# A change to a kernel

A Trainium2 kernel in raw Bass. Each change is traced through the code before it is run; then its result is given, and at the end why.

## The inputs

From the reference program:

~~~python
kernel_name = 'mk_gnn_preln_d4_gnn_r8_d6eeb2'
~~~

The reference program's inputs, by name, type and shape:

~~~text
x: float32 [1250, 512]
src: int32 [21250]
dst: int32 [21250]
edge_attr_128: float32 [21250, 128]
edge_weight: float32 [21250]
edge_weight1: float32 [21250, 1]
L0_gnn_W_self: float32 [512, 512]
L0_gnn_W_neigh: float32 [512, 512]
L0_gnn_bias: float32 [512]
L0_gnn_gamma: float32 [512]
L0_gnn_beta: float32 [512]
L1_gnn_W1: float32 [512, 256]
L1_gnn_b1: float32 [256]
L1_gnn_W2: float32 [256, 512]
L1_gnn_b2: float32 [512]
L2_gnn_W1: float32 [512, 640]
L2_gnn_b1: float32 [512]
L2_gnn_W2: float32 [512, 512]
L2_gnn_b2: float32 [512]
L2_gnn_W_ih: float32 [1536, 512]
L2_gnn_W_hh: float32 [1536, 512]
L2_gnn_b_ih: float32 [1536]
L2_gnn_b_hh: float32 [1536]
L2_gnn_gamma: float32 [512]
L2_gnn_beta: float32 [512]
L2_gnn_run_mean: float32 [512]
L2_gnn_run_var: float32 [512]
L3_gnn_W: float32 [512, 512]
L3_gnn_b: float32 [512]
~~~

## The kernel

This version passes the check below. Parts that the changes do not touch are left out, as marked.

~~~python
from contextlib import ExitStack
import numpy as np
import concourse.bass as bass
from concourse import mybir
F32 = mybir.dt.float32
I32 = mybir.dt.int32
F32R = mybir.dt.float32r
BF16 = mybir.dt.bfloat16
ALU = mybir.AluOpType
ACT = mybir.ActivationFunctionType
AX_X = mybir.AxisListType.X
P = 128
N = 1250
E = 21250
D = 512
DH = 256
DE = 128
NT = -(-N // P)
KT = D // P
# ... lines 20 to 22 left out
COL = 8
J = -(-(JV + 1) // COL) * COL
PAIR = 2 * P
CELLS = NT * NT
# ... lines 27 to 31 left out
AW = CELLS * P
SPARE = 2
EW = DE + 4
LN_EPS = 1e-5
BN_EPS = 1e-5
GROUP = 8
TURN = 8
# ... lines 39 to 43 left out
def build_gnn(nc, x_in, src_in, dst_in, attr_in, w_in, w1_in, w_self, w_neigh, b0, gamma0, beta0,
              w1_1, b1_1, w2_1, b2_1, w1_2, b1_2, w2_2, b2_2, w_ih, w_hh, b_ih, b_hh,
              gamma2, beta2, mean2, var2, w_3, b_3, out):
    cell_rows = nc.dram_tensor("cell_rows", (P * (CELL_CHUNKS + SPARE), 4), F32, kind="Internal").ap()
    dst_rows = nc.dram_tensor("dst_rows", (P * (DST_CHUNKS + SPARE), EW), F32, kind="Internal").ap()
    p_rows = nc.dram_tensor("p_rows", (NT * P, D), F32, kind="Internal").ap()
    stored_blocks = ["w1h", "hh0", "hh1", "hh2", "w3"]
# ... lines 51 to 57 stand in the diff
    with ExitStack() as ctx:
        def sb(name, shape, dt=F32):
            return ctx.enter_context(nc.sbuf_tensor(name, shape, dt))
        def sem(name):
            return ctx.enter_context(nc.semaphore(name))
        def sb_under(name, shape, dt):
            with nc.sbuf_tensor(name, shape, dt) as tensor:
# ... lines 65 to 71 left out
        arena = sb("arena", [P, 2 * AW + 3 * NT * D])
        adj = arena[:, 0:2 * AW]
        matrices = arena[:, 0:3 * AW].rearrange("p (m f) -> p m f", m=3)
        nodes = arena[:, 2 * AW:].rearrange("p (a t d) -> p a t d", a=3, t=NT)
        xs = nodes[:, 0]
        h = nodes[:, 1]
        g = arena[:, 2 * AW + 2 * NT * D:]
        ws = sb("ws", [P, 2, KT, D])
        high = sb_under("high", [P, 4, D], F32R)
        tiles = sb("tiles", [P, 4, D])
        vec = sb("vec", [P, 3, D])
# ... lines 83 to 89 left out
        ones = sb("ones", [P, 1])
        stats = sb("stats", [P, 6])
        mv = sb("mv", [P, NT, 2])
        rstd = sb("rstd", [P, NT])
        one_mv = sb("one_mv", [P, 2])
        one_rstd = sb("one_rstd", [P, 1])
        deg = sb("deg", [P, 2 * NT])
        invc = sb("invc", [P, NT])
        dinv = sb("dinv", [P, NT])
        dmask = sb("dmask", [P, NT])
# ... lines 100 to 104 left out
        cring = tiles[:, 3, 0:COL * 4].rearrange("p (c w) -> p c w", c=COL)
        pb = [ctx.enter_context(nc.psum_tensor(f"pb{n}", [P, 512], F32)) for n in range(8)]
        adj3 = adj.rearrange("p (m c d) -> p m c d", m=2, c=CELLS)
# ... lines 108 to 110 left out
        THIRD = J // 3
# ... lines 112 to 116 left out
        assert 2 * SW + B1 * THIRD <= 2 * AW and B2 * J <= B1 * THIRD
        xf = xs.rearrange("p t d -> p (t d)")
# ... lines 119 to 145 left out
        assert GROUP * P + GROUP // 2 * 3 * P <= arena.shape[1] - 3 * AW
        spare = arena[:, 3 * AW:]
        ohs = spare[:, 0:GROUP * P].rearrange("p (c s) -> p c s", c=GROUP)
        ohd_a = spare[:, GROUP * P:(GROUP + 12) * P].rearrange("p (c m d) -> p c m d", c=4, m=3)
        ohd_b = tiles[:].rearrange("p b f -> p (b f)")[:, 0:12 * P].rearrange("p (c m d) -> p c m d", c=4, m=3)
        deg_parts = spare[:, 0:2 * NT * P].rearrange("p (m t d) -> p m t d", m=2, t=NT)
        def ohd(k, n):
            return ohd_a[:, k:k + n] if k < 4 else ohd_b[:, k - 4:k - 4 + n]
        hf = h.rearrange("p t d -> p (t d)")
        w2_raw = hf[:, 0:KT * D].rearrange("p (k f) -> p k f", k=KT)
        m_out = hf[:, KT * D:2 * KT * D].rearrange("p (k f) -> p k f", k=KT)
        b2_wide = hf[:, 2 * KT * D:2 * KT * D + D].rearrange("p (k f) -> p k f", k=KT)
        c_out = hf[:, 2 * KT * D + D:2 * KT * D + 2 * D]
# ... lines 159 to 167 stand in the diff
        a1 = tiles[:, 2, :].rearrange("p (b f) -> p b f", b=2)
        a1T = tiles[:, 3, :].rearrange("p (b k n) -> p b k n", b=2, k=2)
        y1 = tiles[:, 0:2]
        w1_sb = ws[:, 1].rearrange("p k f -> p (k f)")[:, 0:KT * DH].rearrange("p (k f) -> p k f", k=KT)
        w2_sb = ws[:, 1].rearrange("p k f -> p (k f)")[:, KT * DH:KT * DH + 2 * D].rearrange("p (k f) -> p k f", k=2)
        r2 = g.rearrange("p (t f) -> p t f", t=NT)
        gru_w = adj[:, low.shape[1]:low.shape[1] + 6 * KT * D].rearrange("p (b k f) -> p b k f", b=6, k=KT)
# ... lines 175 to 189 left out
        hgT = [tiles[:, 1], rows[:, 4]]
        r2T = [tiles[:, 0], rows[:, 5]]
# ... lines 192 to 200 left out
        loaded = sem("loaded")
# ... lines 202 to 208 left out
        step = sem("step")
# ... lines 210 to 216 left out
        for_act, act_read = sem("for_act"), sem("act_read")
        for_dve, dve_read = sem("for_dve"), sem("dve_read")
# ... lines 219 to 228 left out
        block_done, block_added = sem("block_done"), sem("block_added")
        adj3_stored = [sem(f"adj3_stored{k}") for k in range(4)]
        adj3_loaded = [sem(f"adj3_loaded{k}") for k in range(2)]
        deg_ready = sem("deg_ready")
        w2_loaded, m_stored = sem("w2_loaded"), sem("m_stored")
        b2_loaded, b2_ready = sem("b2_loaded"), sem("b2_ready")
        xe_loaded = [sem(f"xe_loaded{k}") for k in range(NT)]
# ... lines 236 to 242 stand in the diff
        p_loaded, w3_loaded = sem("p_loaded"), sem("w3_loaded")
        h_ready = sem("h_ready")
        w_loaded = sem("w_loaded")
        p_stored = [sem(f"p_stored{k}") for k in range(2)]
        g_ready = sem("g_ready")
        g_landed = [sem(f"g_landed{k}") for k in range(GROUP)]
# ... lines 249 to 254 left out
        b1_loaded = sem("b1_loaded")
        w1e_loaded = sem("w1e_loaded")
        vec2_loaded = sem("vec2_loaded")
        gate_in, gate_out = sem("gate_in"), sem("gate_out")
        x_done = sem("x_done")
        stored = sem("stored")
# ... lines 261 to 273 stand in the diff
        act_jobs += h1_jobs + [("a1T", t) for t in range(NT)]
        act_jobs += [("h2T", t) for t in range(NT)]
        act_jobs += [(kind, t) for t in range(NT) for kind in ("r2T", "hgT")]
        act_jobs += [("agg3T", t) for t in range(NT)]
        A = numbered(act_jobs)
        dve_jobs = ["prefix1", "prefix2", "tables"] + [("ys", t) for t in range(NT)]
        def sums_then(a, y):
            order = [(a, 0), (a, 1)]
# ... lines 282 to 295 stand in the diff
        wj = {b: A[("w", b, KT - 1 if b else 4)] + 1 for b in range(len(blocks))}
        raw_src = {"w1h": w1_2, "ih0": w_ih, "ih1": w_ih, "ih2": w_ih, "hh0": w_hh, "hh1": w_hh,
                   "hh2": w_hh, "w3": w_3, "self": w_self, "neigh": w_neigh}
        def act_bank(job):
            return pb[A[job] % 4]
        def dve_bank(job):
            return pb[4 + V[job] % 4]
# ... lines 303 to 305 left out
        def store_weights(sp, n):
            sp.wait_ge(act_read, wj[n])
            if n == 0:
                sp.dma_start(w1e_dram, tiles[:, 0]).then_inc(wt_stored[0], 16)
            sp.dma_start(wt_dram[blocks[n][0]], ws[:, n % 2].rearrange("p k f -> p (k f)")).then_inc(wt_stored[n % 2], 16)
        @block.sync
        def _(sp):
# ... lines 313 to 330 left out
            for n, (name, third) in enumerate(blocks):
                if n >= 2:
                    sp.wait_ge(for_act, wj[n - 2])
# ... lines 334 to 342 left out
                if blocks[n - 2][0][0:2] == "ih":
                    gate = blocks[n - 2][1]
                    sp.wait_ge(act_read, A[("c", gate)] + 1)
# ... lines 346 to 348 left out
            for k, v in enumerate((b0, gamma0, beta0)):
                sp.dma_start(vec[:, k], v.rearrange("(a f) -> a f", a=1).to_broadcast([P, D])).then_inc(vec_loaded, 16)
            sp.wait_ge(sorted_all, 1)
            sp.wait_ge(x_free, 1)
            for t in range(NT):
                n = P if t + 1 < NT else LAST
# ... lines 355 to 369 stand in the diff
                         cell_rows.rearrange("(p c) w -> p (c w)", p=P)[:, 0:CELL_CHUNKS * 4]).then_inc(cells_loaded, 16)
            edge_v = attr_in[0:JV * P, :].rearrange("(p j) f -> p j f", j=JV)
# ... lines 372 to 387 stand in the diff
            for t in range(NT - 1):
                if t == 0:
                    sp.wait_ge(adj3_stored[0], 16)
                sp.dma_start(xs[:, t], x_in[t * P:(t + 1) * P, :]).then_inc(loaded, 16)
            sp.dma_start(xs[0:LAST, NT - 1], x_in[(NT - 1) * P:N, :]).then_inc(loaded, 16)
            turns = J // COL
# ... lines 394 to 410 left out
            sp.wait_ge(for_dve, V[("y0", NT - 1)] + 1)
            sp.dma_start(ws[:, 0].rearrange("p k f -> p (k f)"), wt_dram["w1h"]).then_inc(p_loaded, 16)
            sp.wait_ge(for_dve, V[("a1", NT - 1)] + 1)
            sp.dma_start(b1_v, b1_2.rearrange("(a f) -> a f", a=1).to_broadcast([P, D])).then_inc(b1_loaded, 16)
            for v, row in ((bx_v, b_ih[0:D]), (by_v, b_ih[D:2 * D]), (bz_v, b_ih[2 * D:3 * D]),
                           (bw_v, b_hh[2 * D:3 * D]), (sc_v, gamma2), (sh_v, beta2)):
                sp.dma_start(v, row.rearrange("(a f) -> a f", a=1).to_broadcast([P, D])).then_inc(vec2_loaded, 16)
# ... lines 418 to 420 left out
            sp.wait_ge(h_ready, 2 * NT)
            sp.dma_start(vec[:, 0], b_hh[0:D].rearrange("(a f) -> a f", a=1).to_broadcast([P, D])).then_inc(vec2_loaded, 16)
            sp.dma_start(vec[:, 1], b_hh[D:2 * D].rearrange("(a f) -> a f", a=1).to_broadcast([P, D])).then_inc(vec2_loaded, 16)
            for t in range(NT):
                sp.wait_ge(dve_read, V[("p2", t)] + 1)
                sp.dma_start(p_rows[t * P:(t + 1) * P, :], tiles[:, 2 + t % 2]).then_inc(p_stored[t % 2], 16)
# ... lines 427 to 442 left out
            sp.dma_start(vec[:, 0], mean2.rearrange("(a f) -> a f", a=1).to_broadcast([P, D])).then_inc(vec2_loaded, 16)
            sp.dma_start(vec[:, 1], var2.rearrange("(a f) -> a f", a=1).to_broadcast([P, D])).then_inc(vec2_loaded, 16)
            sp.dma_start(vec[:, 2], b_3.rearrange("(a f) -> a f", a=1).to_broadcast([P, D])).then_inc(vec_loaded, 16)
            sp.dma_start(ws[:, 1].rearrange("p k f -> p (k f)"), wt_dram["w3"]).then_inc(w3_loaded, 16)
# ... lines 447 to 455 left out
            for t in range(NT):
                n = P if t + 1 < NT else LAST
                sp.wait_ge(x_done, t + 1)
                sp.dma_start(out[t * P:t * P + n, :], xs[0:n, t]).then_inc(stored, 16)
            sp.wait_ge(stored, 16 * NT)
        @block.gpsimd
        def _(pool):
# ... lines 463 to 483 left out
            nc.gpsimd.memset(ones[:], 1.0).then_inc(const_ready, 1)
# ... lines 485 to 487 left out
            nc.gpsimd.tensor_copy(b2_wide, b2_col.unsqueeze(2).to_broadcast([P, KT, P])).then_inc(b2_ready, 1)
# ... lines 489 to 501 left out
            for part in range(3):
                pool.wait_ge(order_ready[0], part + 1)
                first = part * (THIRD // COL)
                if part == 0:
                    cell_turn(0)
                    first = 1
# ... lines 508 to 510 left out
            def weights_turn(i):
                for q in range(TURN):
# ... lines 513 to 515 left out
                    nc.gpsimd.tensor_tensor(hot[:, :, 1:3], hot[:, :, 0:1].to_broadcast([P, 2, 2, P]),
                                            cellm[:, bass.ds(2 * TURN * i + 2 * q, 2), 2:4].unsqueeze(3).to_broadcast([P, 2, 2, P]),
                                            ALU.mult).then_inc(weighted, 1)
# ... lines 519 to 543 left out
            pool.wait_ge(h_ready, 2 * NT)
# ... lines 545 to 562 left out
        def _(act):
            def copy_job(job, dst, src=None):
                act.wait_ge(for_act, A[job] + 1)
                b = act_bank(job)
                nc.scalar.copy(dst, b[:, 0:src] if src else b[:]).then_inc(act_read, 1)
            for n in range(len(blocks)):
# ... lines 569 to 571 left out
                elif m >= 0:
                    act.wait_ge(for_act, A[("c", blocks[m][1])] + 1)
                for k in range(KT):
                    copy_job(("w", n, k), ws[:, n % 2, k])
                if n == 0:
                    copy_job(("w", 0, 4), tiles[:, 0])
                if blocks[n][0][0:2] == "ih":
# ... lines 579 to 581 left out
                    for k in range(KT):
                        copy_job(("m", gate, k), m_out[:, k])
                    copy_job(("c", gate), c_out)
            def flat(t4):
                return t4.rearrange("p k n -> p (k n)")
            def one_hot_sources():
                def turn(i):
                    for q in range(TURN):
                        at_least(act, block_done, TURN * i + q - 3)
                        for k in (2 * q, 2 * q + 1):
                            ins = nc.scalar.activation(ohs[:, k % GROUP], iota1[:], ACT.Abs,
                                                       bias=cellm[:, bass.ds(2 * TURN * i + k, 1), 0:1].rearrange("p a w -> p (a w)"))
                        ins.then_inc(src_distance, 1)
                        act.wait_ge(src_distance, TURN * i + q + 1)
                        two = ohs[:, 2 * (q % 4):2 * (q % 4) + 2].rearrange("p c s -> p (c s)")
                        nc.scalar.activation(two, two, ACT.Relu, bias=1.0, scale=-1.0).then_inc(src_hot, 1)
# ... lines 598 to 600 left out
            def root(job, ap):
                act.wait_ge(square_ready, ROOT[job] + 1)
                nc.scalar.activation(ap, ap, ACT.Sqrt).then_inc(root_ready, 1)
            act.wait_ge(wt_stored[0], 32)
            root(("he", 0), one_rstd[:])
            root(("he", 1), one_rstd[:])
            for t in range(NT):
                if t >= 2:
                    act.wait_ge(for_dve, V[("ys", t - 2)] + 1)
# ... lines 610 to 646 stand in the diff
                                        ).then_inc(vec_loaded, 16)
                    nc.scalar.dma_start(vec[:, 1], b2_1.rearrange("(a f) -> a f", a=1).to_broadcast([P, D])
                                        ).then_inc(vec_loaded, 16)
                if kind == "g1":
                    act.wait_ge(for_act, A[("g1", t)] + 1)
                    nc.scalar.activation(g1[:, t], act_bank(("g1", t))[:, 0:DH], ACT.Copy,
                                         scale=dinv[:, t:t + 1]).then_inc(act_read, 1)
                else:
                    if t >= 2:
                        act.wait_ge(for_act, A[("g1", t - 2)] + 1)
                    copy_job(("h1T", t), flat(hT[:, t % 2]))
            def turned1(t):
                if t >= 2:
                    act.wait_ge(for_dve, V[("y1", t - 2)] + 1)
                copy_job(("a1T", t), flat(a1T[:, t % 2]), DH)
            turned1(0)
            for t in range(NT):
                if t + 1 < NT:
                    turned1(t + 1)
                if t < NT - 1:
                    root(("n1", t), one_rstd[:])
                    root(("h2", t), one_rstd[:])
            act.wait_ge(for_dve, V[("a1", NT - 1)] + 1)
            for t in range(NT):
                if t >= 2:
                    act.wait_ge(for_dve, V[("p2", t - 2)] + 1)
                copy_job(("h2T", t), flat(h2T[:, t % 2]))
                if t == 0:
                    root(("n1", NT - 1), one_rstd[:])
                if t == 2:
                    root(("h2", NT - 1), one_rstd[:])
# ... lines 678 to 681 left out
            def relu(c, k):
                act.wait_ge(msg_added, c + 1)
                at_least(act, summed, c - 3)
                nc.scalar.activation(high[:, k % 4], rows[:, k % GROUP], ACT.Relu).then_inc(high_ready, 1)
            def hot(c, k):
                act.wait_ge(turned, c + 1)
                nc.scalar.activation(hot_far[:, k % 2], iota1[:], ACT.Abs, bias=erow[:, k % GROUP, DE + 1:DE + 2]).then_inc(hot_distance, 1)
                at_least(act, summed, c - 3)
                act.wait_ge(hot_distance, c + 1)
                nc.scalar.activation(hot_dst[:, k % 4], hot_far[:, k % 2], ACT.Relu, bias=1.0, scale=-1.0).then_inc(hot_ready, 1)
# ... lines 692 to 708 left out
            def copies(t):
                if t >= 2:
                    act.wait_ge(for_dve, V[("in", t - 2)] + 1)
                copy_job(("r2T", t), r2T[t % 2])
                copy_job(("hgT", t), hgT[t % 2])
            def high_matrix(t):
                act.wait_ge(adj3_loaded[t % 2], 16 * (t // 2 + 1))
                if t >= 2:
                    act.wait_ge(for_dve, V[("agg3", t - 2)] + 1)
                nc.scalar.copy(a3[:, t % 2, 0], adj_part3[:, t % 2]).then_inc(high3, 1)
            def high_rows(k):
                act.wait_ge(h_ready, 2 * NT + k + 1)
                nc.scalar.copy(h3[:, 0, k], h[:, k]).then_inc(high3, 1)
            copies(0)
            for t in range(NT):
# ... lines 724 to 728 left out
                if t == NT - 1:
                    act.wait_ge(for_dve, V[("in", t)] + 1)
# ... lines 731 to 741 left out
            def turned3(t):
                if t >= 2:
                    act.wait_ge(for_dve, V[("y3", t - 2)] + 1)
# ... lines 745 to 751 left out
        def _(pe):
            def to_act(job):
                at_least(pe, act_read, A[job] - 3)
                return act_bank(job)
            def to_dve(job):
                at_least(pe, dve_read, V[job] - 3)
                return dve_bank(job)
            def turn_tile(job, tile):
                b = to_act(job)
                k = tile.shape[-1] // P
                for q in range(k):
                    ins = nc.tensor.transpose(b[:, q * P:(q + 1) * P], tile[:, q * P:(q + 1) * P], ident[:])
                ins.then_inc(for_act, 1)
            def sort_products(job, cols):
                b = to_dve(job)
                nc.tensor.matmul(b[:, 0:cols], tri, ptot[:, 0:cols], start=True, stop=True)
                nc.tensor.matmul(b[:, 128:128 + cols], onesq, ptot[:, 0:cols], start=True, stop=True).then_inc(for_dve, 1)
            def linear(job, parts, wide):
                b, done = (to_dve(job), for_dve) if job in V else (to_act(job), for_act)
                n = sum(x.shape[1] for x, _ in parts)
                m = 0
                for x, w in parts:
                    for k in range(x.shape[1]):
                        ins = nc.tensor.matmul(b[:, 0:wide], x[:, k], w[:, k], start=m == 0, stop=m == n - 1)
                        m += 1
                ins.then_inc(done, 1)
            def turn_weights(n):
                pe.wait_ge(raw_loaded[n % 2], 16 * (n // 2 + 1))
                for k in range(5 if n == 0 else KT):
                    b = to_act(("w", n, k))
                    f = (k * P) % 640
                    for o in range(KT):
                        ins = nc.tensor.transpose(b[:, o * P:(o + 1) * P], wst[:, n % 2, o, f:f + P], ident[:])
                    ins.then_inc(for_act, 1)
# ... lines 786 to 788 left out
            for n in range(len(blocks)):
# ... lines 790 to 793 left out
                if blocks[n][0][0:2] == "ih":
# ... lines 795 to 797 left out
                    pe.wait_ge(act_read, wj[n])
                    for k in range(KT + 1):
                        job = ("m", gate, k) if k < KT else ("c", gate)
                        b = to_act(job)
                        for o in range(KT):
                            left = w2_raw[:, o, k * P:(k + 1) * P] if k < KT else b2_wide[:, o]
                            ins = nc.tensor.matmul(b[:], left, ws[:, n % 2, o], start=o == 0, stop=o == KT - 1)
                        ins.then_inc(for_act, 1)
            pe.wait_ge(sorted_all, 1)
            b = to_dve("tables")
            nc.tensor.matmul(b[0:1, 0:P], tabf[:, 0:1], ident[:], start=True, stop=True)
            nc.tensor.matmul(b[0:1, P:2 * P], tabf[:, 1:2], ident[:], start=True, stop=True)
            nc.tensor.matmul(b[0:1, 2 * P:3 * P], tabf[:, 2:3], ident[:], start=True, stop=True).then_inc(for_dve, 1)
            def build_blocks():
                def turn(i):
                    for q in range(TURN):
# ... lines 814 to 817 left out
                        for k in range(2):
                            ins = nc.tensor.matmul(pb[place][:, 0:3 * P], ohs[:, 2 * place + k],
                                                   ohd(2 * place + k, 1).rearrange("p a m d -> p (a m d)"), start=k == 0, stop=k == 1)
                        ins.then_inc(block_done, 1)
                turn(0)
                with pe.Fori(1, CELL_PAIRS // TURN) as i:
                    turn(i)
            pe.wait_ge(he_ready, 1)
            turn_tile(("hsT", 0), he[:, 0])
            for t in range(NT):
                if t + 1 < NT:
                    pe.wait_ge(he_ready, t + 2)
# ... lines 830 to 835 stand in the diff
            def sum_neighbours(job, blocks_of, rows_of, wide):
                b = to_dve(job)
                for s in range(NT):
                    ins = nc.tensor.matmul(b[:, 0:wide], blocks_of[:, s], rows_of[:, s, 0:wide],
# ... lines 840 to 876 stand in the diff
                turn_tile(("h1T", t), h[:, t])
                if t:
                    pe.wait_ge(act_read, A[("h1T", t - 1)] + 1)
                    linear(("g1", t - 1), [(hT[:, (t - 1) % 2], w1_sb)], DH)
            pe.wait_ge(act_read, A[("h1T", NT - 1)] + 1)
            linear(("g1", NT - 1), [(hT[:, (NT - 1) % 2], w1_sb)], DH)
            pe.wait_ge(act_read, A[("g1", NT - 1)] + 1)
            for t in range(NT):
                sum_neighbours(("x1", t), matrix(1, t), g1, DH)
            pe.wait_ge(x1_ready, NT)
            sum_neighbours(("a1", 0), matrix(1, 0), x1, DH)
            sum_neighbours(("a1", 1), matrix(1, 1), x1, DH)
            def turn1(t):
                pe.wait_ge(dve_read, V[("a1", t)] + 1)
                turn_tile(("a1T", t), a1[:, t % 2])
            turn1(0)
            for t in range(NT):
                if t + 2 < NT:
                    sum_neighbours(("a1", t + 2), matrix(1, t + 2), x1, DH)
                if t + 1 < NT:
                    turn1(t + 1)
                pe.wait_ge(act_read, A[("a1T", t)] + 1)
                linear(("y1", t), [(a1T[:, t % 2], w2_sb)], D)
            pe.wait_ge(p_loaded, 16)
            for t in range(NT):
                pe.wait_ge(h_ready, NT + t + 1)
                turn_tile(("h2T", t), h[:, t])
                if t:
                    pe.wait_ge(act_read, A[("h2T", t - 1)] + 1)
                    linear(("p2", t - 1), [(h2T[:, (t - 1) % 2], ws[:, 0])], D)
            pe.wait_ge(act_read, A[("h2T", NT - 1)] + 1)
            linear(("p2", NT - 1), [(h2T[:, (NT - 1) % 2], ws[:, 0])], D)
            pe.wait_ge(w1e_loaded, 16)
            pe.wait_ge(dve_read, V[("p2", NT - 1)] + 1)
# ... lines 911 to 955 left out
            for t in range(NT):
                if t + 1 < NT:
                    turns2(t + 1)
                pe.wait_ge(act_read, A[("hgT", t)] + 1)
# ... lines 960 to 965 left out
            def sum_neighbours3(t):
                b = to_dve(("agg3", t))
                pe.wait_ge(low3, A_LOW3[t])
                for k in range(NT):
                    if t == 0:
                        pe.wait_ge(low3, k + 2)
                    for left, right in ((0, 0), (0, 1), (1, 0)):
                        ins = nc.tensor.matmul(b[:], a3[:, t % 2, left, k], h3[:, right, k], start=k == 0 and left + right == 0,
                                               stop=k == NT - 1 and left == 1)
                ins.then_inc(for_dve, 1)
            def turn3(t):
                pe.wait_ge(dve_read, V[("agg3", t)] + 1)
# ... lines 978 to 981 left out
            for t in range(NT):
# ... lines 983 to 986 left out
                pe.wait_ge(act_read, A[("agg3T", t)] + 1)
                linear(("y3", t), [(hT[:, t % 2], ws[:, 1])], D)
        @block.vector
        def _(dve):
            chain = [0]
            def link(ins):
                chain[0] += 1
                ins.then_inc(step, 1)
                dve.wait_ge(step, chain[0])
            vts, vtt, vstt = nc.vector.tensor_scalar, nc.vector.tensor_tensor, nc.vector.scalar_tensor_tensor
# ... lines 997 to 1016 left out
            def places(buckets, bucket_of, chunks, job, idx, tab_cols, width, ready):
# ... lines 1018 to 1025 left out
                vtt(ptot[:, 1:buckets], pcum[:, 1:buckets], pcum[:, 0:buckets - 1],
                    ALU.subtract).then_inc(totals_ready, 1)
                b = dve_bank(job)
                dve.wait_ge(for_dve, V[job] + 1)
                link(vts(cnts[:, 0:buckets], b[:, 128:128 + buckets], float(PAIR - 1), None, ALU.add))
                link(nc.vector.tensor_copy(cnti[:, 0:buckets], cnts[:, 0:buckets]))
                link(vts(cnti[:, 0:buckets], cnti[:, 0:buckets], 8, None, ALU.arith_shift_right))
# ... lines 1033 to 1035 left out
                link(vtt(offs[:, 0:buckets], endp[:, 0:buckets], nsup[:, 0:buckets], ALU.subtract))
                link(vts(offs[:, 0:buckets], offs[:, 0:buckets], float(PAIR), None, ALU.mult))
                link(nc.vector.memset(offs[:, buckets - 1:buckets], float(chunks * P)))
                link(vtt(offs[:, 0:buckets], offs[:, 0:buckets], b[:, 0:buckets], ALU.add))
                link(vtt(offs[:, 0:buckets], offs[:, 0:buckets], pcum[:, 0:buckets], ALU.subtract))
                link(vtt(offs[:, 0:buckets], offs[:, 0:buckets], ptot[:, 0:buckets], ALU.add))
                ins = vts(offs[:, 0:buckets], offs[:, 0:buckets], -1.0, None, ALU.add)
                ins.then_inc(dve_read, 1)
                dve.wait_ge(dve_read, V[job] + 1)
                for lo in range(0, J, width):
                    c = slice(lo, lo + width)
                    part = sel[:, 0:buckets * width].rearrange("p (b j) -> p b j", b=buckets)
                    for q in range(buckets):
                        ins = vstt(part[:, q], csb[:, q, c], offs[:, q:q + 1], ohb[:, q, c], ALU.add, ALU.mult)
                    link(ins)
                    link(nc.vector.tensor_reduce(sum_a[:, c], part.rearrange("p b j -> p j b"), AX_X, ALU.add))
                    link(nc.vector.tensor_copy(t_i[:, c], sum_a[:, c]))
                    link(vts(t_j[:, c], t_i[:, c], 7, None, ALU.arith_shift_right))
                    link(vts(t_i[:, c], t_i[:, c], P - 1, None, ALU.bitwise_and))
                    link(nc.vector.tensor_copy(sum_a[:, c], t_i[:, c]))
                    link(nc.vector.tensor_copy(sum_b[:, c], t_j[:, c]))
                    link(vstt(sum_a[:, c], sum_a[:, c], float(chunks + SPARE), sum_b[:, c], ALU.mult, ALU.add))
                    nc.vector.tensor_copy(idx[:, c], sum_a[:, c]).then_inc(ready, 1)
                for n, col in enumerate(tab_cols):
                    link(vts(cmp_t[:, 0:buckets - 1], endp[:, 0:buckets - 1], pidx[:, n:n + 1], None, ALU.is_le))
                    link(nc.vector.tensor_reduce(tabf[:, col:col + 1], cmp_t[:, 0:buckets - 1], AX_X, ALU.add))
            places(B1, cell_b, CELL_CHUNKS, "prefix1", idx1, [0, 1], THIRD, order_ready[0])
            link(vts(tabf[:, 0:2], tabf[:, 0:2], float(CELLS - 1), float(P), ALU.min, ALU.mult))
            places(B2, dt_b, DST_CHUNKS, "prefix2", idx2, [2], J, order_ready[1])
            vts(tabf[:, 2:3], tabf[:, 2:3], float(NT - 1), float(D), ALU.min, ALU.mult).then_inc(sorted_all, 1)
            nc.vector.memset(xs[:, NT - 1], 0.0).then_inc(x_free, 1)
            nc.vector.memset(adj[:, 6 * D:], 0.0)
            b = dve_bank("tables")
            dve.wait_ge(for_dve, V["tables"] + 1)
            link(nc.vector.tensor_copy(cell_at, b[0:1, 0:CELL_PAIRS]))
            nc.vector.tensor_copy(dst_at, b[0:1, 2 * P:2 * P + DST_PAIRS]).then_inc(dve_read, 1)
            dve.wait_ge(dve_read, V["tables"] + 1)
            def inverse_root(job, ap, square):
                square.then_inc(square_ready, 1)
                dve.wait_ge(root_ready, ROOT[job] + 1)
                link(nc.vector.reciprocal(ap, ap))
            def layernorm(job, dst, src):
                link(nc.vector.bn_stats(stats[:], src))
# ... lines 1079 to 1089 stand in the diff
                dve.wait_ge(dve_read, V[job] + 1)
            dve.wait_ge(vec_loaded, 48)
            def norm0(t):
                if t >= 4:
                    dve.wait_ge(he_stored[t % 4], 16 * (t // 4))
                    dve.wait_ge(for_act, A[("hsT", t - 4)] + 1)
                dve.wait_ge(xe_loaded[t], 16)
                layernorm(("he", t), he[:, t % 4], xs[:, t])
                vts(he[:, t % 4], he[:, t % 4], 0.0, None, ALU.max).then_inc(he_ready, 1)
            norm0(0)
            norm0(1)
            for t in range(NT):
# ... lines 1102 to 1105 left out
                read(("ys", t), lambda b: vtt(ye[:, t % 2], b[:], vec[:, 0], ALU.add))
            dve.wait_ge(for_act, A[("hsT", NT - 1)] + 1)
            dve.wait_ge(m_stored, 16 * 6)
            for k in range(4):
                dve.wait_ge(he_stored[k], 16 * ((NT + 3 - k) // 4))
# ... lines 1111 to 1113 left out
            link(nc.vector.memset(arena[:, 2 * AW:3 * AW], 0.0))
            def hots(i, q):
                n = TURN * i + q
                at_least(dve, block_done, n - 3)
                vtt(ohd(2 * (q % 4), 2)[:, :, 0], iota1[:].unsqueeze(1).to_broadcast([P, 2, P]),
                    cellm[:, bass.ds(2 * TURN * i + 2 * q, 2), 1:2].to_broadcast([P, 2, P]), ALU.is_equal).then_inc(dst_hot, 1)
# ... lines 1120 to 1131 left out
            dve.wait_ge(cells_loaded, 16)
            dve.wait_ge(wt_stored[0], 32)
            turns = CELL_PAIRS // TURN
            for q in range(3):
                hots(0, q)
            turn(0, False)
            with dve.Fori(1, turns - 1) as i:
# ... lines 1139 to 1186 stand in the diff
                read(("x1", t), lambda b: vtt(x, b[:, 0:DH], g1[:, t], ALU.add))
                link(vstt(x, x, dinv[:, t:t + 1], vec[:, 0, 0:DH], ALU.mult, ALU.add))
                vts(x, x, 0.0, dinv[:, t:t + 1], ALU.max, ALU.mult).then_inc(x1_ready, 1)
            dve.wait_ge(x1_ready, NT)
            def sum1(t):
                if t >= 2:
                    dve.wait_ge(for_act, A[("a1T", t - 2)] + 1)
                read(("a1", t), lambda b: vtt(a1[:, t % 2], b[:, 0:DH], x1[:, t], ALU.add))
            sum1(0)
            sum1(1)
            for t in range(NT):
# ... lines 1198 to 1200 left out
                read(("y1", t), lambda b: vstt(y, b[:], dinv[:, t:t + 1], vec[:, 1], ALU.mult, ALU.add))
                link(nc.vector.tensor_tensor_reduce(h[:, t], y, y, 1.0, 0.0, ALU.mult, ALU.add, one_rstd[:]))
                inverse_root(("n1", t), one_rstd[:], vts(one_rstd[:], one_rstd[:], 1e-24, None, ALU.max))
                link(vstt(xs[:, t], y, one_rstd[:], xs[:, t], ALU.mult, ALU.add))
                layernorm(("h2", t), h[:, t], xs[:, t])
                vts(h[:, t], h[:, t], 0.0, None, ALU.max).then_inc(h_ready, 1)
            dve.wait_ge(b1_loaded, 16)
            for t in range(NT):
                if t >= 2:
                    dve.wait_ge(p_stored[t % 2], 16 * (t // 2))
                read(("p2", t), lambda b: vtt(tiles[:, 2 + t % 2], b[:], b1_v, ALU.add))
            dve.wait_ge(vec2_loaded, 16 * 11)
            link(vtt(bx_v, bx_v, vec[:, 0], ALU.add))
            vtt(by_v, by_v, vec[:, 1], ALU.add).then_inc(vec_folded, 1)
# ... lines 1215 to 1219 left out
            def low(i, k):
                dve.wait_ge(high_ready, GROUP * i + k + 1)
                vstt(low_part[:, k % 4], rows[:, k], 0.0, high[:, k % 4].bitcast(F32), ALU.max, ALU.subtract).then_inc(msg_ready, 1)
# ... lines 1223 to 1229 left out
            def turn(i, first, last):
# ... lines 1231 to 1252 left out
            def low_matrix(t):
                dve.wait_ge(high3, A_LOW3[t])
                vtt(a3[:, t % 2, 1], adj_part3[:, t % 2], a3[:, t % 2, 0].bitcast(F32), ALU.subtract).then_inc(low3, 1)
            def low_rows(k):
                dve.wait_ge(high3, k + 2)
                vtt(h3[:, 1, k], h[:, k], h3[:, 0, k].bitcast(F32), ALU.subtract).then_inc(low3, 1)
            for t in range(NT):
# ... lines 1260 to 1287 left out
                vts(h[:, t], h[:, t], 0.0, None, ALU.max).then_inc(h_ready, 1)
            dve.wait_ge(vec_loaded, 96)
            def sum3(t):
                if t >= 2:
                    dve.wait_ge(for_act, A[("agg3T", t - 2)] + 1)
# ... lines 1293 to 1299 left out
            for t in range(NT):
# ... lines 1301 to 1305 left out
                vtt(xs[:, t], xs[:, t], vec[:, 2], ALU.add).then_inc(x_done, 1)
# ... lines 1307 to 1325 left out
~~~

## The check

Each version is built for the chip and then run in the instruction-level simulator with its race detector on. The run must end, and the outputs must be finite and agree with the reference within bounds. A version can fail by a data race, a semaphore race, a deadlock, NaN or inf, wrong values, a read of memory that it has not written, or a refusal by the build. The simulator fills memory that was never written with NaN and refuses most reads of bytes that still belong to an earlier tile.

## Change 1, to the kernel above

~~~diff
--- before.py
+++ after.py
@@ -51,7 +51,7 @@
     wt_names = stored_blocks + ["m0", "m1", "m2"]
     wt_dram = {n: nc.dram_tensor("wt_" + n, (P, KT * D), F32, kind="Internal").ap() for n in wt_names}
     c_dram = [nc.dram_tensor(f"c{k}", (P, D), F32, kind="Internal").ap() for k in range(3)]
-    h0_dram = nc.dram_tensor("h0", (P, NT * D), F32, kind="Internal").ap()
+    z_dram = nc.dram_tensor("z", (P, NT * D), F32, kind="Internal").ap()
     ys_dram = nc.dram_tensor("ys", (P, NT * D), F32, kind="Internal").ap()
     adj3_dram = nc.dram_tensor("adj3", (P, AW), F32, kind="Internal").ap()
     w1e_dram = nc.dram_tensor("wt_w1e", (P, D), F32, kind="Internal").ap()
@@ -159,9 +159,7 @@
         b2_col = vec[:, 0, 0:KT]
         early = adj[:, 0:6 * D].rearrange("p (b f) -> p b f", b=6)
         he, ye = early[:, 0:4], early[:, 4:6]
-        agg0 = g[:, 2048:2048 + 2 * D].rearrange("p (b f) -> p b f", b=2)
-        aggT0 = g[:, 3072:3072 + 2 * D].rearrange("p (b k n) -> p b k n", b=2, k=KT)
-        y0 = g[:, 4096:4096 + 2 * D].rearrange("p (b f) -> p b f", b=2)
+        y0 = tiles[:, 2:4]
         hT = tiles[:, 0:2].rearrange("p b (k n) -> p b k n", k=KT)
         g1 = g[:, 0:NT * DH].rearrange("p (t f) -> p t f", t=NT)
         x1 = g[:, NT * DH:2 * NT * DH].rearrange("p (t f) -> p t f", t=NT)
@@ -236,7 +234,8 @@
         he_ready = sem("he_ready")
         he_stored = [sem(f"he_stored{k}") for k in range(4)]
         ye_stored = [sem(f"ye_stored{k}") for k in range(2)]
-        h0_loaded = [sem(f"h0_loaded{k}") for k in range(2)]
+        z_loaded = [sem(f"z_loaded{k}") for k in range(2)]
+        norm_ready = sem("norm_ready")
         ys_loaded = [sem(f"ys_loaded{k}") for k in range(2)]
         y_used = sem("y_used")
         high3, low3 = sem("high3"), sem("low3")
@@ -261,13 +260,15 @@
         blocks = [("w1h", 0), ("hh0", 0), ("hh1", 1), ("hh2", 2), ("w3", 0), ("ih0", 0), ("ih1", 1), ("ih2", 2),
                   ("neigh", 0), ("self", 0)]
         PREFIX2_AFTER = 8
+        DINV_AFTER = 5
         act_jobs = []
         for n, (name, third) in enumerate(blocks):
             act_jobs += [("w", n, k) for k in range(5 if n == 0 else KT)]
             if name[0:2] == "ih":
                 act_jobs += [("m", third, k) for k in range(KT)] + [("c", third)]
-        act_jobs += [("hsT", t) for t in range(NT)]
-        act_jobs += ["deg"] + [("agg0T", t) for t in range(NT)]
+        for t in range(NT + 1):
+            act_jobs += ([("hsT", t)] if t < NT else []) + ([("zs", t - 1)] if t else [])
+        act_jobs += ["deg0", "deg1"]
         h1_jobs = [("h1T", 0)]
         for t in range(NT):
             h1_jobs += ([("h1T", t + 1)] if t + 1 < NT else []) + [("g1", t)]
@@ -282,14 +283,16 @@
             for t in range(NT):
                 order += ([(a, t + 2)] if t + 2 < NT else []) + [(y, t)]
             return order
-        dve_jobs += sums_then("agg0", "y0")
+        dve_jobs += [("y0", t) for t in range(NT)]
         dve_jobs += [("x1", t) for t in range(NT)] + sums_then("a1", "y1")
         dve_jobs += [("p2", t) for t in range(NT)]
         for t in range(NT):
             dve_jobs += [("r", t), ("z", t), ("hn", t), ("in", t)]
         dve_jobs += sums_then("agg3", "y3")
         V = numbered(dve_jobs)
-        root_jobs = [("he", t) for t in range(NT)] + ["dinv"] + [("y0", t) for t in range(NT - 1)] + ["h1", ("y0", NT - 1), ("h1", NT - 1)]
+        root_jobs = [("he", t) for t in range(NT)]
+        for t in range(NT):
+            root_jobs += [("y0", t), ("h1", t)] + (["dinv"] if t == DINV_AFTER else [])
         root_jobs += [(kind, t) for t in range(NT) for kind in ("n1", "h2")] + ["bn"] + [("h3", t) for t in range(NT)]
         ROOT = numbered(root_jobs)
         A_LOW3 = [1] + [NT + 1 + t for t in range(1, NT)]
@@ -355,15 +358,15 @@
                 sp.dma_start(xs[0:n, t], x_in[t * P:t * P + n, :]).then_inc(xe_loaded[t], 16)
             for t in range(1, NT + 2):
                 if t <= NT:
-                    sp.wait_ge(he_ready, t)
-                    sp.dma_start(h0_dram[:, (t - 1) * D:t * D], he[:, (t - 1) % 4]).then_inc(he_stored[(t - 1) % 4], 16)
+                    sp.wait_ge(act_read, A[("zs", t - 1)] + 1)
+                    sp.dma_start(z_dram[:, (t - 1) * D:t * D], he[:, (t - 1) % 4]).then_inc(he_stored[(t - 1) % 4], 16)
                 if t >= 2:
                     sp.wait_ge(dve_read, V[("ys", t - 2)] + 1)
                     sp.dma_start(ys_dram[:, (t - 2) * D:(t - 1) * D], ye[:, t % 2]).then_inc(ye_stored[t % 2], 16)
             sp.wait_ge(for_dve, V[("ys", NT - 1)] + 1)
             for k in range(4):
                 sp.wait_ge(he_stored[k], 16 * ((NT + 3 - k) // 4))
-            sp.dma_start(ws[:, 1].rearrange("p k f -> p (k f)"), h0_dram[:, 0:KT * D]).then_inc(h0_loaded[0], 16)
+            sp.dma_start(ws[:].rearrange("p b k f -> p (b k f)"), z_dram[:, 0:2 * KT * D]).then_inc(z_loaded[0], 16)
             for k in range(COL):
                 sp.wait_ge(c_scattered[k], 16 * (J // COL))
             sp.dma_start(cellm[:].rearrange("p c w -> p (c w)"),
@@ -372,16 +375,16 @@
             for q in range(2):
                 sp.dma_start(ering[:, 4 * q:4 * q + 4, 0:DE], edge_v[:, 4 * q:4 * q + 4, :]).then_inc(e_loaded[q], 16)
             sp.wait_ge(block_added, CELL_PAIRS)
-            edges3 = [0, NT * D, (NT + KT) * D, 2 * NT * D, AW]
+            edges3 = [0, NT * D, (NT + 2 * KT) * D, 2 * NT * D, AW]
             def store3(k):
                 part3 = slice(edges3[k], edges3[k + 1])
                 sp.dma_start(adj3_dram[:, part3], matrices[:, 2, part3]).then_inc(adj3_stored[k], 16)
             store3(2)
             sp.wait_ge(adj3_stored[2], 16)
-            sp.dma_start(hf[:, KT * D:], h0_dram[:, KT * D:]).then_inc(h0_loaded[1], 16)
+            sp.dma_start(hf[:, 2 * KT * D:], z_dram[:, 2 * KT * D:]).then_inc(z_loaded[1], 16)
+            store3(0)
             store3(3)
             store3(1)
-            store3(0)
             for k in range(2):
                 sp.wait_ge(ye_stored[k], 16 * (NT // 2))
             sp.wait_ge(x_free, 2)
@@ -610,37 +613,37 @@
                 copy_job(("hsT", t), flat(hT[:, t % 2]))
                 if t + 2 < NT:
                     root(("he", t + 2), one_rstd[:])
+                if t:
+                    copy_job(("zs", t - 1), he[:, (t - 1) % 4])
+            copy_job(("zs", NT - 1), he[:, (NT - 1) % 4])
             act.wait_ge(cells_loaded, 16)
             act.wait_ge(for_act, wj[len(blocks) - 1])
             one_hot_sources()
-            copy_job("deg", deg[:], 2 * NT)
-            root("dinv", dinv[:])
+            copy_job("deg0", deg[:, 0:NT], NT)
             def load_ys(t):
                 nc.scalar.dma_start(y0[:, t % 2], ys_dram[:, t * D:(t + 1) * D]).then_inc(ys_loaded[t % 2], 16)
             load_ys(0)
             load_ys(1)
-            def turned0(t):
-                if t >= 2:
-                    act.wait_ge(for_dve, V[("y0", t - 2)] + 1)
-                copy_job(("agg0T", t), flat(aggT0[:, t % 2]))
-            turned0(0)
-            for t in range(NT):
-                if t + 1 < NT:
-                    turned0(t + 1)
-                if t < NT - 1:
-                    root(("y0", t), one_rstd[:])
+            for t in range(NT):
+                if t == DINV_AFTER:
+                    copy_job("deg1", deg[:, NT:2 * NT], NT)
+                root(("y0", t), one_rstd[:])
                 if 1 <= t < NT - 1:
                     act.wait_ge(y_used, t)
                     load_ys(t + 1)
-            act.wait_ge(for_dve, V[("agg0", NT - 1)] + 1)
+                root(("h1", t), rstd[:, t:t + 1])
+                act.wait_ge(norm_ready, t + 1)
+                if t == 0:
+                    act.wait_ge(adj3_stored[1], 16)
+                if t == 2 * KT:
+                    act.wait_ge(for_dve, V[("y0", NT - 1)] + 1)
+                nc.scalar.activation(h[:, t], xs[:, t], ACT.Relu, bias=mv[:, t, 0:1], scale=rstd[:, t:t + 1]).then_inc(h_ready, 1)
+                if t == DINV_AFTER:
+                    root("dinv", dinv[:])
+            act.wait_ge(for_dve, V[("y0", NT - 1)] + 1)
             nc.scalar.dma_start(w1_sb, w1_1.rearrange("(k p) f -> p k f", p=P)).then_inc(w_loaded, 16)
             nc.scalar.dma_start(w2_sb, w2_1.rearrange("(k p) f -> p k f", p=P)).then_inc(w_loaded, 16)
-            root("h1", rstd[:, 0:NT - 1])
             for n, (kind, t) in enumerate(h1_jobs):
-                if n == 5:
-                    root(("y0", NT - 1), one_rstd[:])
-                if n == 9:
-                    root(("h1", NT - 1), rstd[:, NT - 1:NT])
                 if n == len(h1_jobs) - 2:
                     act.wait_ge(h_ready, NT)
                     nc.scalar.dma_start(vec[:, 0, 0:DH], b1_1.rearrange("(a f) -> a f", a=1).to_broadcast([P, DH])
@@ -830,6 +833,7 @@
                     turn_tile(("hsT", t + 1), he[:, (t + 1) % 4])
                 pe.wait_ge(act_read, A[("hsT", t)] + 1)
                 linear(("ys", t), [(hT[:, t % 2], ws[:, 1])], D)
+                linear(("zs", t), [(hT[:, t % 2], ws[:, 0])], D)
             build_blocks()
             def matrix(m, t):
                 return adj3[:, m, t * NT:(t + 1) * NT]
@@ -840,37 +844,32 @@
                                            start=s == 0, stop=s == NT - 1)
                 ins.then_inc(for_dve, 1)
             def sum0(t, tiles_of):
-                b = to_dve(("agg0", t))
+                b = to_dve(("y0", t))
                 for s in tiles_of:
-                    ins = nc.tensor.matmul(b[:], matrix(0, t)[:, s], ws[:, 1, s] if s < KT else h[:, s],
+                    ins = nc.tensor.matmul(b[:], matrix(0, t)[:, s], ws[:, s // KT, s % KT] if s < 2 * KT else h[:, s],
                                            start=s == 0, stop=s == NT - 1)
                 if tiles_of[-1] == NT - 1:
                     ins.then_inc(for_dve, 1)
+            def degrees(m):
+                pe.wait_ge(deg_ready, m + 1)
+                b = to_act(f"deg{m}")
+                for t in range(NT):
+                    ins = nc.tensor.matmul(b[:, t:t + 1], deg_parts[:, m, t], ones[:], start=True, stop=True)
+                ins.then_inc(for_act, 1)
             pe.wait_ge(block_added, CELL_PAIRS)
-            pe.wait_ge(h0_loaded[0], 16)
-            for t in range(3):
-                sum0(t, range(KT))
-            pe.wait_ge(h0_loaded[1], 16)
-            sum0(0, range(KT, NT))
-            sum0(1, range(KT, NT))
-            pe.wait_ge(deg_ready, 1)
-            b = to_act("deg")
-            for m in range(2):
-                for t in range(NT):
-                    ins = nc.tensor.matmul(b[:, m * NT + t:m * NT + t + 1], deg_parts[:, m, t], ones[:], start=True, stop=True)
-            ins.then_inc(for_act, 1)
-            def turn0(t):
-                pe.wait_ge(dve_read, V[("agg0", t)] + 1)
-                turn_tile(("agg0T", t), agg0[:, t % 2])
-            for t in range(NT):
-                if t + 2 < NT:
-                    sum0(t + 2, range(KT, NT) if t == 0 else range(NT))
-                if t == 0:
-                    turn0(0)
-                if t + 1 < NT:
-                    turn0(t + 1)
-                pe.wait_ge(act_read, A[("agg0T", t)] + 1)
-                linear(("y0", t), [(aggT0[:, t % 2], ws[:, 0])], D)
+            pe.wait_ge(z_loaded[0], 16)
+            for t in range(2):
+                sum0(t, range(2 * KT))
+            pe.wait_ge(z_loaded[1], 16)
+            for t in range(2):
+                sum0(t, range(2 * KT, NT))
+            sum0(2, range(NT))
+            sum0(3, range(NT))
+            degrees(0)
+            for t in range(4, NT):
+                sum0(t, range(NT))
+                if t == 7:
+                    degrees(1)
             pe.wait_ge(w_loaded, 32)
             for t in range(NT):
                 pe.wait_ge(h_ready, t + 1)
@@ -1079,11 +1078,6 @@
                 link(nc.vector.bn_aggr(one_mv[:], stats[:]))
                 inverse_root(job, one_rstd[:], vts(one_rstd[:], one_mv[:, 1:2], LN_EPS, None, ALU.add))
                 link(vts(dst, src, one_mv[:, 0:1], one_rstd[:], ALU.subtract, ALU.mult))
-            def relu_norm(job, first, end):
-                inverse_root(job, rstd[:, first:end], vts(rstd[:, first:end], mv[:, first:end, 1], LN_EPS, None, ALU.add))
-                for t in range(first, end):
-                    link(vts(h[:, t], xs[:, t], mv[:, t, 0:1], rstd[:, t:t + 1], ALU.subtract, ALU.mult))
-                    vts(h[:, t], h[:, t], 0.0, None, ALU.max).then_inc(h_ready, 1)
             def read(job, emit):
                 dve.wait_ge(for_dve, V[job] + 1)
                 emit(dve_bank(job)).then_inc(dve_read, 1)
@@ -1139,48 +1133,49 @@
                 turn(i, False)
             turn(turns - 1, True)
             dve.wait_ge(block_added, CELL_PAIRS)
-            for m in range(2):
-                for t in range(NT):
-                    ins = nc.vector.tensor_reduce(deg_parts[:, m, t], adj3[:, m, t * NT:(t + 1) * NT].rearrange("p s d -> p d s"),
-                                                  AX_X, ALU.add)
+            def degree(m, t):
+                return nc.vector.tensor_reduce(deg_parts[:, m, t], adj3[:, m, t * NT:(t + 1) * NT].rearrange("p s d -> p d s"),
+                                               AX_X, ALU.add)
+            for t in range(NT):
+                ins = degree(0, t)
             ins.then_inc(deg_ready, 1)
             dve.wait_ge(adj3_stored[0], 16)
             nc.vector.memset(xs[:, NT - 1], 0.0).then_inc(x_free, 1)
-            dve.wait_ge(act_read, A["deg"] + 1)
+            for t in range(6):
+                degree(1, t)
+            dve.wait_ge(act_read, A["deg0"] + 1)
             link(vts(invc[:], deg[:, 0:NT], 1.0, None, ALU.max))
             link(nc.vector.reciprocal(invc[:], invc[:]))
-            link(vts(dmask[:], deg[:, NT:2 * NT], 1.0, None, ALU.add))
-            inverse_root("dinv", dinv[:], vts(dinv[:], dmask[:], 2.0 ** -116, None, ALU.max))
-            link(vts(dmask[:], dmask[:], 0.0, None, ALU.is_gt))
-            link(vtt(dinv[:], dinv[:], dmask[:], ALU.mult))
-            dve.wait_ge(adj3_stored[3], 16)
-            def mean0(t):
-                if t >= 2:
-                    dve.wait_ge(for_act, A[("agg0T", t - 2)] + 1)
-                read(("agg0", t), lambda b: vts(agg0[:, t % 2], b[:], invc[:, t:t + 1], None, ALU.mult))
-            mean0(0)
-            mean0(1)
-            for t in range(NT):
-                if t + 2 < NT:
-                    mean0(t + 2)
-                if t == NT - 1:
-                    dve.wait_ge(adj3_stored[1], 16)
-                    relu_norm("h1", 0, NT - 1)
+            dve.wait_ge(loaded, 16 * NT)
+            link(vtt(xs, xs, vec[:, 2:3].to_broadcast([P, NT, D]), ALU.add))
+            for t in range(NT):
                 y = y0[:, t % 2]
                 dve.wait_ge(ys_loaded[t % 2], 16 * (t // 2 + 1))
-                read(("y0", t), lambda b: vtt(y, b[:], y, ALU.add))
-                layernorm(("y0", t), y, y)
-                link(vtt(y, y, vec[:, 1], ALU.mult))
-                link(vtt(y, y, vec[:, 2], ALU.add))
                 if t == 0:
-                    dve.wait_ge(loaded, 16 * NT)
+                    dve.wait_ge(adj3_stored[3], 16)
+                read(("y0", t), lambda b: vstt(y, b[:], invc[:, t:t + 1], y, ALU.mult, ALU.add))
+                link(nc.vector.bn_stats(stats[:], y))
+                link(nc.vector.bn_aggr(one_mv[:], stats[:]))
+                inverse_root(("y0", t), one_rstd[:], vts(one_rstd[:], one_mv[:, 1:2], LN_EPS, None, ALU.add))
+                link(vstt(y, y, one_mv[:, 0:1], vec[:, 1], ALU.subtract, ALU.mult))
                 chain[0] += 1
-                vtt(xs[:, t], xs[:, t], y, ALU.add).then_inc(step, 1)
+                vstt(xs[:, t], y, one_rstd[:], xs[:, t], ALU.mult, ALU.add).then_inc(step, 1)
                 dve.wait_ge(step, chain[0])
                 dve.sem_inc(y_used, 1)
                 link(nc.vector.bn_stats(stats[:], xs[:, t]))
                 link(nc.vector.bn_aggr(mv[:, t], stats[:]))
-            relu_norm(("h1", NT - 1), NT - 1, NT)
+                inverse_root(("h1", t), rstd[:, t:t + 1], vts(rstd[:, t:t + 1], mv[:, t, 1:2], LN_EPS, None, ALU.add))
+                vts(mv[:, t, 0:1], mv[:, t, 0:1], rstd[:, t:t + 1], -1.0, ALU.mult, ALU.mult).then_inc(norm_ready, 1)
+                if t < 4:
+                    ins = degree(1, 6 + t)
+                    if t == 3:
+                        ins.then_inc(deg_ready, 1)
+                if t == DINV_AFTER:
+                    dve.wait_ge(act_read, A["deg1"] + 1)
+                    link(vts(dmask[:], deg[:, NT:2 * NT], 1.0, None, ALU.add))
+                    inverse_root("dinv", dinv[:], vts(dinv[:], dmask[:], 2.0 ** -116, None, ALU.max))
+                    link(vts(dmask[:], dmask[:], 0.0, None, ALU.is_gt))
+                    link(vtt(dinv[:], dinv[:], dmask[:], ALU.mult))
             dve.wait_ge(vec_loaded, 80)
             for t in range(NT):
                 x = x1[:, t]
~~~

### Trace

1. The hunks in order.
   - `h0_dram` becomes `z_dram`.
   - `agg0` and `aggT0` go, and `y0` moves to `tiles[:, 2:4]`.
   - `z_loaded` and `norm_ready` are new semaphores.
   - Act jobs gain `zs` and split `deg` into `deg0`/`deg1`. Dve jobs keep only `y0`. Roots become y0,h1 per tile, with dinv after tile 5.
   - SP stores z from `he`, loads z tiles 0..7 into all of `ws` and 8..9 into `hf`, moves an edge of `edges3`, and reorders the stores.
   - ACT copies `zs`, `deg0` and `deg1`, takes the roots, and writes `h` by a Relu activation.
   - PE adds the `zs` linear, `sum0` straight into y0 banks, and `degrees(m)`.
   - DVE drops `relu_norm`, splits the degrees, adds `vec[:, 2]` to `xs` at once, and uses fused forms.

2. Geometry: NT=10, KT=4, D=512, AW=12800. In the arena, xs is 25600..30720, h is 30720..35840 and g is 35840..40960. Matrix 2 covers xs, h and g[0:2560]. `spare` and `deg_parts` are g[2560:5120]. The new edges are 0, 5120, 9216, 10240, 12800. Part 1 is h tiles 0..7, part 2 is h tiles 8..9, part 3 is g[0:2560]. The load into `hf[:, 4096:]` hits exactly part 2 and follows `sp.wait_ge(adj3_stored[2], 16)`.

3. Act job order. The list is hsT0, hsT1, zs0, hsT2, zs1, ..., hsT9, zs8, zs9, deg0, deg1. PE issues turn hsT0, then per t: hsT(t+1), ys(t), zs(t), which is the same act order. ACT copies hsT(t), then zs(t-1), then zs9 after the loop: the same again. `linear` picks `for_act` for zs because zs is not in V.

4. Is `hT[:, t % 2]` overwritten while zs(t-2) still reads it? ACT waits `V[("ys", t - 2)] + 1`, which does not cover zs. The copy itself waits `for_act >= A[("hsT", t)] + 1`, though, and hsT(t) is issued after zs(t-2). Matmuls complete in program order on this engine, as the Trainium skill's TensorE page states. The count also includes zs(t-2).

5. Does the `he` ring deadlock? DVE's norm0(4) needs `he_stored[0] >= 16`, which is SP's store after ACT's zs0. ACT copies zs0 in trip 1, after root he3, and he3 comes from norm0(3), which has no store wait. Then root he4 in ACT trip 2 finds norm0(4) free. norm0(5) needs zs1, copied in ACT trip 2 after that root. Middle trip: norm0(t+2) needs zs(t-2), copied in trip t-1 after root he(t+1). The last, norm0(9), needs `he_stored[1] >= 32`, that is z5. Lines 1102 to 1105 are left out; the root order fits norm0 two tiles ahead. No cycle.
   ACT's write to `he[:, (t-1)%4]` follows the hsT(t-1) transpose through zs(t-1) on `for_act`.

6. Weights against `ws`. Block 8 is neigh in `ws[:, 0]` and block 9 is self in `ws[:, 1]`; zs takes index 0 and ys index 1, so both are right. The load of z over all of `ws` waits for ys9 and all ten `he_stored` stores (3,3,2,2), hence zs9. `ws[:, s // KT, s % KT]` for s=0..7 walks the 4096 loaded columns in order. Later overwrites (`w1_sb` from ACT, wt w1h from SP) both wait `for_dve` for y0,9.

7. Leaving the hs phase. DVE clears `adj` (over `he`) and writes `ohd_b` (tiles 0..2, over hT) after all `he_stored` waits, so zs9 is done. PE reuses banks 0..3 in build_blocks. ACT's zs9 read completed before `cells_loaded`, because SP passed `he_stored` first and ACT waits `cells_loaded` before `src_hot`.

8. `y0` in tiles 2 and 3. The old owners are `ohd_b` (tiles 0..2) and `cring` (tile 3). load_ys follows deg0's copy, whose matmul follows `block_added`. The cring scatters finished before `cells_loaded`. `ering` needs 8*132 = 1056 columns and is filled while ohd_b is live, so it cannot sit in the remaining tile. Reload: `load_ys(t+1)` waits `y_used >= t`, meaning tile t-1 has been consumed. `a1` and `a1T` take tiles 2 and 3 only in the later phase.

9. PE banks. y0 tiles 0..3 use four different banks, and the open groups 0 and 1 are in separate banks. y0,4 waits for the read of y0,0. `range(8, 10)[-1]` is 9, so each job increments once, in order. degrees(0) needs deg_ready 1, given before DVE reads any y0. degrees(1) follows sum0(7), which needs y0,3 read, and deg_ready 2, given at the end of DVE t=3. ACT copies deg1 at t=5 before root y0,5, so there is no cycle. In the degree bank each matmul has `start=True` on its own column and none accumulates.

10. DVE and ACT in the tile loop. The root list is y0,0, h1,0, ..., y0,5, h1,5, dinv, ...; both engines follow it. ACT at t: root y0, y_used t (from DVE t-1), root h1, `norm_ready >= t+1`, activation. Nothing DVE needs waits on something later. At t=8 ACT waits for y0,9, which needs only the read of y0,5.
    At t=5 DVE waits `act_read` for deg1, then square/root dinv: ACT has already passed the copy and takes dinv after its activation.

11. Is `h` safe to write? For t<8 the third matrix's part 1 must be stored: `adj3_stored[1]` at t=0. Tiles 8 and 9 hold z: the y0,9 wait at t == 2*KT = 8 closes that. `g1` in g[0:2560] comes after DVE's `adj3_stored[3]` wait, seen through norm_ready. `x1` over `deg_parts` follows DVE's deg1 wait.

12. Values. Mean aggregation commutes with the neigh weight, so A·z·invc + ys equals the old sum. LN becomes (y-mean)*gamma, then *rstd + (xs+beta): the same algebra. mv[0] becomes -mean*rstd, and Relu(rstd*x + bias) matches an ACTIVATE's scale-and-bias form. The `xs` addition waits `loaded >= 160`, and tile 9's pad rows were zeroed before `x_free`. Pad rows give finite values.

13. Do ACT's `h_ready` increments mix with DVE's later ones? DVE's first (h2) needs y1, hence g1,9, hence all ten ACT increments and ACT's own NT wait. The vec reload of b1_1/b2_1 comes after h_ready 10, past DVE's last use of gamma. `dinv` is finished by linked operations before norm_ready 7, and g1 reads it after norm_ready 10.

14. Operand legality. vstt reads one PSUM tensor plus an SBUF tensor. The two vts scalars are a [P,1] pointer and an immediate. `vec[:, 2:3].to_broadcast` has shape [P,10,512]. SBUF does not grow, and the semaphores grow by one.

15. Every followed suspicion is closed by a wait. The riskiest accesses are ACT's write of `h[:, 8]` and `h[:, 9]` over z, closed by the `V[("y0", NT - 1)] + 1` wait, and the reuse of `hT` by zs, closed by the `for_act` count. What remains is unseen lines that might name a removed job or buffer. The forecast is a pass.

Verdict before the run: it passes the check (chance of passing: 88 in 100).

### Result

The version passed the check.

## Why change 1 passed

A near version failed with a data race:

~~~text
RaceCondition: Single-core race (core 0)
WRITE(arena) without proper synchronization with prior op WRITE(arena) which is DVE instruction #867, but this WRITE is only synchronized with DVE instructions through #860. The current op is SDMA packets on HWDGE queue of Activation (qActDynamicHW) engines 0,1,2,3,4,5,6,7,8,9,10,11,12,13,14,15 (#0 on engine 0).
Prior Instruction I-6025 : DVE TensorReduce out=[dt.float32@arena_set+40320:[[40960, 128], [1, 128]]] in=[dt.float32@arena_set+19200:[[40960, 128], [1, 128], [128, 10]]] op=AluOpType.add axis=AxisListType.X 
[cut]
~~~

From that version to this one:

~~~diff
--- before.py
+++ after.py
@@ -160,5 +160,5 @@
         early = adj[:, 0:6 * D].rearrange("p (b f) -> p b f", b=6)
         he, ye = early[:, 0:4], early[:, 4:6]
-        y0 = g[:, 4096:4096 + 2 * D].rearrange("p (b f) -> p b f", b=2)
+        y0 = tiles[:, 2:4]
         hT = tiles[:, 0:2].rearrange("p b (k n) -> p b k n", k=KT)
         g1 = g[:, 0:NT * DH].rearrange("p (t f) -> p t f", t=NT)
~~~

The easiest place to break is the `y0` buffer against the degree work that now overlaps it in time. `deg_parts` fills arena columns 38400 to 40960.

In the near version `y0 = g[:, 4096:4096 + 2 * D]` sat at 39936 to 40960. That is over the parts `degree(1, 2)` to `degree(1, 9)`.

ACT issues `load_ys(0)` after `copy_job("deg0", ...)`. Through PE's `pe.wait_ge(deg_ready, m + 1)` this orders it only after the first ten DVE reductions. DVE then runs `degree(1, t)` for t = 0 to 5 with nothing holding the load back. The message's write at 40320 is 38400 + 15·128, which is `degree(1, 5)`. The gap from #860 to #867 fits the `xs` memset plus six reductions.

`y0 = tiles[:, 2:4]` removes that overlap. In `tiles` the old owners are finished. `ohd_b` (1536 columns, tiles 0 to 2) is last read by block matmuls that precede `degrees(0)` on PE. `cring` in tile 3 is drained by SP's `c_scattered` waits before `cells_loaded`, for which ACT waits.

The rule comes from the message and the code: two writes to the same bytes need an order, and the `deg0` chain covers only the first half of the degrees.

On a chip. No chip run of this version is shown, and a pass in the simulator leaves that open.

The trace in hindsight. The forecast was right. Step 8 carries the case: it clears the former users of tiles 2 and 3. It never says why `y0` had to leave `g`. Step 2 gives `deg_parts` as g[2560:5120], but no step sets the old `y0` at g[4096:5120] against it, and step 15 ranks other accesses as riskiest.

Step 1 is false in "Dve jobs keep only `y0`": only the `agg0` jobs go, while `x1`, `a1`, `y1`, `p2` and the rest stay.

Step 5 rested partly on the left-out `norm0` lines, step 7 on the left-out choice of `place`, and step 8 inferred where `ering` lies from its size. The pass settles these for the simulator, along with the `he` ring and the split degree jobs.

To carry over. When a reduction is split so that its second half runs later, check every buffer sharing its scratch. A wait on the first half's result orders nothing after the second half's writes.
